# A change to a kernel

A Trainium2 kernel in raw Bass. Each change is traced through the code before it is run; then its result is given, and at the end why.

## The inputs

From the reference program:

~~~python
kernel_name = 'mk_xattn_ffn_d1_seqx_r2_876ec2'
~~~

The reference program's inputs, by name, type and shape:

~~~text
x: float32 [4, 1024, 512]
ctx_1024: float32 [4, 2048, 512]
mask_BxS_bf1: bool [4, 1024]
L0_xattn_W_q: float32 [512, 512]
L0_xattn_W_k: float32 [512, 512]
L0_xattn_W_v: float32 [512, 512]
L0_xattn_W_o: float32 [512, 512]
L0_ffn_rhs: float32 [512, 512]
~~~

## The kernel

This version passes the check below. Parts that the changes do not touch are left out, as marked.

~~~python
import math
from contextlib import ExitStack
import concourse.bass as bass
from concourse import mybir
F32, F32R, BF16, U8, I32 = mybir.dt.float32, mybir.dt.float32r, mybir.dt.bfloat16, mybir.dt.uint8, mybir.dt.int32
ALU, ACT, AX = mybir.AluOpType, mybir.ActivationFunctionType, mybir.AxisListType
B, SQ, SK, D, H = 4, 1024, 2048, 512, 16
DH = D // H
G = 4
P = 128
KC = D // P
QB = 512
KT = SK // P
STEPS = 2 * KT
LAG = 2
RING = 4
CTX_HALF = 256
ROWS = 256
EPS = 1e-5
ROUND = 1.5 * 2 ** 23
CLIP = 50.0
SAFE_NORMS = 0.96 * CLIP * CLIP * DH
CREDIT = 1
THIRDS = 3
BOTH = {
# ... lines 26 to 38 left out
FIRST_BATCH = {**BOTH, 4: [("K", 0, 3)], 6: [], 7: [("V", 0, 0, 0)], 12: [], 13: [("load_x", 1), ("V", 0, 1, 2), ("split", 1)], 14: [("X", 0)]}
ENDING = {
# ... lines 41 to 45 left out
ENDING_LAST = {
# ... lines 47 to 68 left out
    def add(slot, *events):
        plan[slot] = list(events) + plan[slot]
# ... lines 71 to 83 left out
PIECES = "KVXQOTFNRU"
SOON = "KQXNOF"
STAGE_C = ("O", "T", "F", "orows", "load_xr", "quant", "whole", "out")
AHEAD = (("load_raw", 2), ("split", 2))
PER_BATCH = ("N", "bound", "flag")
DIRECT = (14, 15)
D_BANK = 6
ROW_TILES = 3
PAIRS = {"O": (1, 3, 10), "norm": (2, 4, 11), "quant": (3, 5, 12), "whole": (4, 6, 13), "T": (5, 7, 14), "F": (6, 9, 15)}
class Segment:
    def __init__(self, s, a, b, c, prev, batch, part):
        self.s, self.a, self.b, self.c = s, a, b, c
        self.prev = prev
        self.batch, self.part = batch, part
        self.last_a = a and batch == B - 2 and part == G - 1
        self.final = b and not a
        self.halves = [((2 * part + h) % G, part // 2) if self.final else (part, h) for h in range(2)]
        plan = {} if not a else {**(BOTH if c else FIRST_BATCH), **(ENDING_LAST if part == G - 1 else ENDING)} if b else alone(s)
        self.plan = {slot: [p for p in events if self.keeps(p)] for slot, events in plan.items()}
        self.direct = DIRECT if self.final or self.last_a else ()
        self.added = [kt for kt in range(KT) if kt not in self.direct]
        self.adds = len(self.added) - 1
    def keeps(self, p):
        if p[0] in STAGE_C:
            return self.c
        if p[0] in PER_BATCH:
            return self.a and self.part == G - 1
        return self.a and not (self.last_a and p in AHEAD)
    def at(self, slot):
        return self.plan.get(slot, [])
    def pieces(self, slot):
        return [p for p in self.at(slot) if p[0] in PIECES]
    def count(self, *kinds):
        return sum(p[0] in kinds and not (p[0] in "VO" and p[-1]) for slot in range(STEPS) for p in self.at(slot))
    def has(self, *event):
        return sum(p == event for slot in range(STEPS) for p in self.at(slot))
    def opens(self, p):
        return self.part == 0 and (p[0] == "Q" or p[1] == 0)
    def tiles(self):
        out = []
        for slot in range(STEPS):
            for p in self.pieces(slot):
                if p[0] not in "VO" or p[-1] == 0:
                    out.append(p[:-1] if p[0] in "VO" else p)
        return out
    def nth(self, *tile):
        ended = [p[:-1] if p[0] in "VO" else p for slot in range(STEPS) for p in self.pieces(slot) if p[0] not in "VO" or p[-1] == THIRDS - 1]
        return ended.index(tile) + 1
    def adds_to(self, kt):
        return max(self.added.index(kt), 1) if kt in self.added else None
SEGMENTS = []
# ... lines 135 to 139 left out
FIRST_B, FIRST_C = (min(s for s, g in enumerate(SEGMENTS) if on(g)) for on in (lambda g: g.b, lambda g: g.c))
for before, segment in zip(SEGMENTS, SEGMENTS[1:]):
    segment.before = before
EVACUATED = {"K": "lo_done", "Q": "lo_done", "X": "lo_done", "V": "v_copied", "O": "x1_done", "T": "qT_copied", "F": "y_scaled",
             "N": "norms_read", "R": "scale_copied", "U": "rhs_copied"}
class Tile:
    def __init__(self, seg, key, bank, done, before):
        self.s, self.key, self.bank = seg.s, key, bank
        self.freed = EVACUATED[key[0]]
        self.done = done
        self.before = before
def lay_out_tiles():
    last, table, ring = {}, {}, 0
    for seg in SEGMENTS:
        done, turn = {}, 0
# ... lines 155 to 167 left out
TILES = lay_out_tiles()
LAST_ALONE = {this.bank: this for this in TILES.values() if not SEGMENTS[this.s].b}
LAST_BOTH = {this.bank: this for this in TILES.values() if SEGMENTS[this.s].b}
STAGED = 12
COUNTS = {
# ... lines 173 to 199 left out
    def __init__(self, sems, s):
        self.sems, self.s = sems, s
    def per(self, name, seg):
        if callable(COUNTS[name]):
            return COUNTS[name](seg)
        a, b, c = COUNTS[name]
        return a * seg.a + b * seg.b + c * seg.c
    def wait_alone(self, eng, name, k):
        self.wait(eng, name, k)
        eng.sem_inc(self.sems["waits_alone"], 1)
    def wait(self, eng, name, k):
        value = CREDIT + sum(self.per(name, g) for g in SEGMENTS[:self.s]) + k
        if value >= 1:
            eng.wait_ge(self.sems[name], value)
def program(nc, x, ctxT, mask, wqT, wkT, wvT, woT, rhsT, out):
    es = ExitStack()
    with es:
        def sb(name, shape, dt=F32):
            return es.enter_context(nc.sbuf_tensor(name, shape, dt))
        def pb(name, shape, dt=F32):
            return es.enter_context(nc.psum_tensor(name, shape, dt))
        def sem(name):
            return es.enter_context(nc.semaphore(name))
        k_parts = nc.dram_tensor("k_parts", (B * G, 2, P, SK), F32).ap()
        q_parts = nc.dram_tensor("q_parts", (B * G, 2, P, SQ), F32).ap()
        v_parts = nc.dram_tensor("v_parts", (B * G, P, KT, P), F32).ap()
        o_parts = nc.dram_tensor("o_parts", (B * G, 2, P, SQ), F32).ap()
        recip_row = nc.dram_tensor("recip_row", (G, QB), F32).ap()
        w_hi = {n: sb(f"w{n}_hi", [P, KC, D], F32R) for n in "qkvo"}
        w_lo = {n: sb(f"w{n}_lo", [P, KC, D], F32R) for n in "qkvo"}
        rhs_q = sb("rhs_q", [P, KC, D], BF16)
        rhs_scale = sb("rhs_scale", [P, D])
        ident = sb("ident", [P, P])
# ... lines 233 to 241 left out
        probs = sb("probs", [P, RING, G, QB])
        acc = sb("acc", [P, G, QB])
        raw = sb("raw", [P, KC, CTX_HALF])
        ctx_hi = sb("ctx_hi", [P, KC, CTX_HALF], F32R)
        ctx_lo = sb("ctx_lo", [P, KC, CTX_HALF], F32R)
# ... lines 247 to 253 left out
        normed = sb("normed", [P, D])
# ... lines 255 to 286 left out
        def stage_of(seg, n):
            hi, lo, bufs = (stage_hi, stage_lo, 2) if seg.b else (stages_alone[:, 0], stages_alone[:, 1], 4)
            return hi[:, n % bufs, :], lo[:, n % bufs, :], n % bufs, n // bufs
        class Buffers:
            def __init__(self, seg, t):
                self.raw, self.hi, self.lo, self.x_in = raw, ctx_hi, ctx_lo, x_in[:, :]
                if not seg.b and t % 2:
                    self.raw = alone_area[:, 0:KC * CTX_HALF].rearrange("p (k t) -> p k t", k=KC)
                    self.hi, self.lo = split_alone[:, 0], split_alone[:, 1]
                    self.x_in = alone_area[:, 2 * D:3 * D]
        scores = pb("scores", [P, 4, QB])
        wsum = pb("wsum", [P, QB])
        tile = pb("tile", [P, 3, QB])
        dsum = tile[:, D_BANK - 4, :]
        def bank_of(seg, key):
            bank = TILES[seg.s, key].bank
            return scores[:, bank, :] if bank < 4 else tile[:, bank - 4, :]
        names = list(COUNTS)
        sems = {n: sem(n) for n in names}
        sems["waits_alone"] = sem("waits_alone")
        w_loaded = {w: sem(f"w{w}_loaded") for w in "kvqo"}
        w_hi_done, w_done = sem("w_hi_done"), sem("w_done")
        rhs_loaded, mask_loaded, mask_done = sem("rhs_loaded"), sem("mask_loaded"), sem("mask_done")
        rhs_chain, rhs8_ready = sem("rhs_chain"), sem("rhs8_ready")
        const_made, diag_ready = sem("const_made"), sem("diag_ready")
        CHUNKS = [slice(0, 2), slice(2, KC)]
        staging = {w: probs[:, i, :, :] for i, w in enumerate("kvqo")}
        first_raw, first_wk = [sem(f"first_raw{n}") for n in range(2)], [sem(f"first_wk{n}") for n in range(2)]
        first_ctx_hi, first_ctx_split, first_wk_hi, first_wk_split = (sem("first_" + n) for n in ("ctx_hi", "ctx_split", "wk_hi", "wk_split"))
        block = es.enter_context(nc.Block())
        NCONST = 6
        def runs(body, between):
            for s, seg in enumerate(SEGMENTS):
                if s in (FIRST_B, FIRST_C):
                    between(Counter(sems, s))
                body(seg, Counter(sems, s))
        LAST = (B - 2) * SQ // P
        NROWS, FULL = 2 * SQ // P, ROW_TILES * G
# ... lines 325 to 329 left out
        end_bf = v_sb[:, :, :].rearrange("p a b -> p (a b)").bitcast(BF16).rearrange("p (u t d) -> p u t d", u=2, t=4)
        def f_x1(n):
            return (xr, x_in)[n % 2][:, :] if n < FULL else acc[:, n % 4, :]
        def f_n(n):
            return (normed, v_stage)[n % 2][:, :] if n < FULL else probs[:, 0, n % 4, :]
        def f_q8(n):
            return raw[:, n % 2, :].bitcast(BF16) if n < FULL else end_bf[:, 0, n % 4, :]
        def f_qT(n):
            return (raw[:, 2 + n % 2, :].bitcast(BF16) if n < FULL else end_bf[:, 1, n % 4, :]).rearrange("p (k t) -> p k t", k=KC)
        f_hi, f_lo = (w[:, :, :].rearrange("p k t -> p (k t)")[:, 0:QB] for w in (row_hi, row_lo))
        f_names = [f"{name}{n}" for name, count in (("x_loaded", 2), ("x_last", 4), ("y_stored", 2)) for n in range(count)] + [f"rows_loaded{n}" for n in range(7)] + \
            ["o_full", "x1_done", "chain", "var_ready", "rstd_ready", "shifted", "applied", "inv_ready", "rounded", "q8_ready", "t_full", "qT_copied", "f_full",
             "y_scaled", "y_added", "inverted", "normed", "hi_done", "lo_done"]
        fs = {n: sem("f_" + n) for n in f_names}
        at_end = Counter(sems, len(SEGMENTS))
        def one(ap, n):
            return ap[:, n % 4:n % 4 + 1]
        def row_tile(seg, pair, event):
            if seg.final and pair in PAIRS[event]:
                return ROW_TILES * seg.part + PAIRS[event].index(pair)
            return None
        def score_banks(seg, slot, pair):
            if not seg.final:
                return scores[:, 2 * pair:2 * pair + 2, :]
            turn = (2 * (STEPS * seg.part + slot) + pair) % 3
            return (scores[:, 0:2, :], scores[:, 2:4, :], tile[:, 0:2, :])[turn]
        def residual(dve, link, n, src):
            if n < FULL:
                dve.wait_ge(fs[f"x_loaded{n % 2}"], 16 * (n // 2 + 1))
            else:
                dve.wait_ge(fs[f"x_last{n % 4}"], 16)
            dve.wait_ge(fs["o_full"], n + 1)
            nc.vector.scalar_tensor_tensor(f_x1(n), src, mask_f[:, LAST + n:LAST + n + 1], f_x1(n), ALU.mult, ALU.add) \
                .then_inc(fs["x1_done"], 1)
            dve.wait_ge(fs["x1_done"], n + 1)
            link(nc.vector.bn_stats(f_stats[:, n % 4, :], f_x1(n)))
            link(nc.vector.bn_aggr(f_mean_var[:, n % 4, :], f_stats[:, n % 4, :]))
            nc.vector.tensor_scalar(one(f_var, n), f_mean_var[:, n % 4, 1:2], EPS, None, ALU.add).then_inc(fs["var_ready"], 1)
        def quantise(dve, link, n):
            link(nc.vector.tensor_reduce(one(f_amax, n), f_n(n), AX.X, ALU.max, apply_absolute_value=True))
            link(nc.vector.tensor_scalar(one(f_scale, n), one(f_amax, n), 1e-12, 1.0 / 127.0, ALU.max, ALU.mult))
            nc.vector.reciprocal(one(f_inv, n), one(f_scale, n)).then_inc(fs["inv_ready"], 1)
        def scale_rows(dve, n, src):
            dve.wait_ge(fs["f_full"], n + 1)
            nc.vector.scalar_tensor_tensor(f_n(n), src, one(f_scale, n), rhs_scale[:, :], ALU.mult, ALU.mult).then_inc(fs["y_scaled"], 1)
        def whole_rows(act, n):
            act.wait_ge(fs["inv_ready"], n + 1)
            nc.scalar.activation(f_n(n), f_n(n), ACT.Identity, bias=round_up[:, 0:1], scale=one(f_inv, n)).then_inc(fs["rounded"], 1)
            act.wait_ge(fs["rounded"], n + 1)
            if 2 <= n < FULL:
                act.wait_ge(fs["t_full"], n - 1)
            nc.scalar.activation(f_q8(n), f_n(n), ACT.Copy, bias=-ROUND).then_inc(fs["q8_ready"], 1)
        def copy_turned(act, n, src):
            act.wait_ge(fs["t_full"], n + 1)
            if 2 <= n < FULL:
                act.wait_ge(fs["f_full"], n - 1)
            nc.scalar.copy(f_qT(n), src[:, 0:QB // 2].bitcast(BF16).rearrange("p (k t) -> p k t", k=KC)).then_inc(fs["qT_copied"], 1)
        def turn_rows(pe, n, dst):
            pe.wait_ge(fs["q8_ready"], n + 1)
            for kc in range(KC):
                last = nc.tensor.transpose(dst[:, 0:QB // 2].bitcast(BF16)[:, kc * P:(kc + 1) * P], f_q8(n)[:, kc * P:(kc + 1) * P], ident_bf[:, :])
            last.then_inc(fs["t_full"], 1)
        def feed_forward(pe, n, dst):
            pe.wait_ge(fs["qT_copied"], n + 1)
            for kc in range(KC):
                last = nc.tensor.matmul(dst, f_qT(n)[:, kc, :], rhs_q[:, kc, :], start=(kc == 0), stop=(kc == KC - 1))
            last.then_inc(fs["f_full"], 1)
        def power_rows(pool, n):
            pool.wait_ge(fs["var_ready"], n + 1)
            nc.gpsimd.tensor_tensor(one(f_rstd, n), one(f_var, n), minus_half[:, :], ALU.pow).then_inc(fs["rstd_ready"], 1)
        def add_rows(eng, tensor_tensor, n):
            eng.wait_ge(fs["y_scaled"], n + 1)
            tensor_tensor(f_n(n), f_n(n), f_x1(n), ALU.add).then_inc(fs["y_added"], 1)
        def load_x_rows(sp, n):
            if n >= 2:
                sp.wait_ge(fs["y_added"], n - 1)
            sp.dma_start(f_x1(n), x[LAST + n, :, :]).then_inc(fs[f"x_loaded{n % 2}"], 16)
        def store_rows(sp, n):
            sp.wait_ge(fs["y_added"], n + 1)
            sp.dma_start(out[LAST + n, :, :], f_n(n)).then_inc(fs[f"y_stored{n % 2}"], 16)
        def load_o_rows(sp, block, heads, cols, done):
            j, at = (B - 2 + block // 2) * G, block % 2 * QB
            for part in range(2):
                sp.dma_start(f_rows[block][part][:, heads, cols].bitcast(F32),
                             o_parts[j + heads.start:j + heads.stop, part, :, at + cols.start:at + cols.stop].rearrange("g p t -> p g t")) \
                    .then_inc(fs[done], 16)
        def last_rows_sync(sp):
            at_end.wait_alone(sp, "acc_summed", 0)
            for n in range(FULL, NROWS):
                sp.dma_start(f_x1(n), x[LAST + n, :, :]).then_inc(fs[f"x_last{n % 4}"], 16)
            for n in range(FULL - 1, NROWS):
                store_rows(sp, n)
            for n in range(2):
                sp.wait_ge(fs[f"y_stored{n}"], 16 * NROWS // 2)
            at_end.wait_alone(sp, "y_stored", 0)
            at_end.wait_alone(sp, "o_stored", -32)
        def last_rows_tensor(pe):
            at_end.wait(pe, "exp_done", 0)
            def project(n, chunks, stat):
                for kc in chunks:
                    for part, w in ((0, w_hi["o"]), (1, w_hi["o"]), (0, w_lo["o"])):
                        last = nc.tensor.matmul(scores[:, n % 4, :], stat(part, kc), w[:, kc, :],
                                                start=(kc == 0 and part == 0 and w is w_hi["o"]), stop=(kc == KC - 1 and w is w_lo["o"]))
                return last
            def turn(n):
                if n >= FULL + 2:
                    pe.wait_ge(fs["qT_copied"], n - 1)
                turn_rows(pe, n, tile[:, n % 2, :])
            for n in range(FULL, NROWS):
                if n == FULL:
                    pe.wait_ge(fs["rows_loaded3"], 32)
                project(n, (0, 1), lambda part, kc: f_rows[3][part][:, kc, n % 4 * P:(n % 4 + 1) * P])
                if n == FULL:
                    pe.wait_ge(fs["rows_loaded4"], 32)
                project(n, (2,), lambda part, kc: f_rows[3][part][:, kc, n % 4 * P:(n % 4 + 1) * P])
                pe.wait_ge(fs["lo_done"], n - FULL + 1)
                project(n, (KC - 1,), lambda part, kc: (f_hi, f_lo)[part][:, n % 4 * P:(n % 4 + 1) * P]).then_inc(fs["o_full"], 1)
                if n == NROWS - 2:
                    turn(FULL)
            for n in range(FULL, NROWS):
                if n > FULL:
                    turn(n)
                if n >= FULL + 2:
                    pe.wait_ge(fs["y_scaled"], n - 1)
                elif n == FULL:
                    pe.wait_ge(fs["normed"], NROWS - FULL)
                feed_forward(pe, n, (wsum[:, :], dsum)[n % 2])
        def last_rows_scalar(act):
            for n in range(NROWS - FULL):
                act.wait_ge(fs["normed"], n + 1)
                nc.scalar.copy(f_hi[:, n * P:(n + 1) * P], sums[:, n * P:(n + 1) * P]).then_inc(fs["hi_done"], 1)
            for n in range(FULL, NROWS):
                act.wait_ge(fs["shifted"], n - FULL + 1)
                nc.scalar.activation(f_n(n), f_x1(n), ACT.Identity, bias=one(f_var, n), scale=one(f_rstd, n)).then_inc(fs["applied"], 1)
                if n > FULL:
                    copy_turned(act, n - 1, tile[:, (n - 1) % 2, :])
                whole_rows(act, n)
            copy_turned(act, NROWS - 1, tile[:, (NROWS - 1) % 2, :])
        def last_rows_vector(dve, link):
# ... lines 469 to 471 left out
            for n in range(count):
                nc.vector.reciprocal(denoms[:, n * P:(n + 1) * P], dsum[:, n * P:(n + 1) * P]).then_inc(fs["inverted"], 1)
            at_end.wait(dve, "step_summed", 0)
            at_end.wait(dve, "acc_summed", 0)
            def low(n):
                dve.wait_ge(fs["hi_done"], n + 1)
                nc.vector.tensor_tensor(f_lo[:, n * P:(n + 1) * P], sums[:, n * P:(n + 1) * P], f_hi[:, n * P:(n + 1) * P].bitcast(F32), ALU.subtract) \
                    .then_inc(fs["lo_done"], 1)
            for n in range(count):
                dve.wait_ge(fs["inverted"], n + 1)
                nc.vector.tensor_tensor(sums[:, n * P:(n + 1) * P], wsum[:, n * P:(n + 1) * P], denoms[:, n * P:(n + 1) * P], ALU.mult) \
                    .then_inc(fs["normed"], 1)
                if n:
                    low(n - 1)
# ... lines 486 to 491 left out
                    quantise(dve, link, n - 1)
                if n < NROWS:
                    dve.wait_ge(fs["rstd_ready"], n + 1)
                    nc.vector.tensor_scalar(one(f_var, n), one(f_rstd, n), f_mean_var[:, n % 4, 0:1], -1.0, ALU.mult, ALU.mult).then_inc(fs["shifted"], 1)
                if n >= FULL + 2:
                    scale_rows(dve, n - 2, (wsum[:, :], dsum)[n % 2])
        def last_rows_gpsimd(pool):
            for n in range(FULL, NROWS + 2):
                if n < NROWS:
                    power_rows(pool, n)
                if n >= FULL + 2:
                    add_rows(pool, nc.gpsimd.tensor_tensor, n - 2)
        def load_k(eng, j, quarter):
            src = k_parts[j, :, :, quarter * 4 * P:(quarter + 1) * 4 * P]
            for part in range(2):
                for twice in range(2):
                    at = 64 * twice + 32 * part
                    eng.dma_start(k_stack[at:at + DH, quarter, :, :].bitcast(F32),
                                 src[part].rearrange("(h d) t -> d h t", d=DH)).then_inc(sems[f"k_loaded{quarter}"], 16)
        def load_q(eng, j, qb, half=None):
            src, at = q_parts[j, :, :, qb * QB:(qb + 1) * QB], qb if half is None else half
            for r in range(4):
                eng.dma_start(q_stack[DH * r:DH * r + DH, at, :, :].bitcast(F32),
                             src[r // 2].rearrange("(h d) t -> d h t", d=DH)).then_inc(sems[f"q_loaded{at}"], 16)
        @block.sync
        def _(sp):
            def load_weight(w, src):
                sp.dma_start(staging[w], src).then_inc(w_loaded[w], 16)
            for n, chunks in enumerate(CHUNKS):
                sp.dma_start(raw[:, chunks, :], ctxT[0, :, chunks, 0:CTX_HALF]).then_inc(first_raw[n], 16)
                sp.dma_start(staging["k"][:, chunks, :], wkT[:, chunks, :]).then_inc(first_wk[n], 16)
            for n in names:
                sp.sem_inc(sems[n], CREDIT)
            sp.sem_inc(sems["raw_loaded0"], 16)
            sp.dma_start(Buffers(SEGMENTS[0], 1).raw, ctxT[0, :, :, CTX_HALF:2 * CTX_HALF]).then_inc(sems["raw_loaded1"], 16)
            load_weight("v", wvT)
            def load_last():
                sp.dma_start(rhs_raw[:, :, :], rhsT).then_inc(rhs_loaded, 16)
                sp.dma_start(mask_u8[:, :], mask).then_inc(mask_loaded, 16)
            def load_v(j, quarter):
                sp.dma_start(v_sb[:, 4 * quarter:4 * quarter + 4, :], v_parts[j, :, 4 * quarter:4 * quarter + 4, :]) \
                    .then_inc(sems[f"v_loaded{quarter}"], 16)
            def load_orows(b, c):
                for part, dst in ((0, row_hi), (1, row_lo)):
                    sp.dma_start(dst[:, :, :].bitcast(F32),
                                 o_parts[(b - 1) * G:b * G, part, :, c * ROWS:(c + 1) * ROWS].rearrange("g p t -> p g t")) \
                        .then_inc(sems["orows_loaded"], 16)
            def all_parts_stored(ct, *others):
                for n in [f"{part}_stored{n}" for part in ("hi", "lo") for n in range(4)] + list(others):
                    ct.wait_alone(sp, n, 0)
# ... lines 542 to 607 left out
            def first_rows(seg, ct):
                ct.wait_alone(sp, "y_added", 2)
                load_x_rows(sp, 0)
                ct.wait_alone(sp, "tile_full", seg.nth("Q", 3))
                ct.wait_alone(sp, "o_stored", 32)
                load_o_rows(sp, 0, slice(0, G), slice(0, P), "rows_loaded0")
                load_x_rows(sp, 1)
                load_o_rows(sp, 0, slice(0, G), slice(P, QB), "rows_loaded5")
            def iteration(seg, ct):
# ... lines 617 to 619 left out
                for slot in range(STEPS):
# ... lines 621 to 679 left out
                    for p in seg.pieces(slot):
# ... lines 681 to 683 left out
                        if kind in "KQ":
# ... lines 685 to 689 left out
                            for part, ready, src, stored in ((0, "hi_done", hi, f"hi_stored{n}"), (1, "lo_done", lo, f"lo_stored{n}")):
                                ct.wait_alone(sp, ready, seen_hi)
                                sp.dma_start(dst[(b + 1) * G + m, part, :, at:at + width], src.bitcast(F32)).then_inc(sems[stored], 16)
                            stage += 1
                        if kind == "V" and p[3] == THIRDS - 1:
# ... lines 695 to 708 left out
                if seg.last_a:
                    first_rows(seg, ct)
            last_rows_sync(sp)
        @block.tensor
        def _(pe):
            pe.wait_ge(const_made, NCONST)
            def three_passes(dst, stat, mov, third, by_chunk=False):
                (sh, sl), (mh, ml) = stat, mov
                todo = [(kc, s, m) for kc in range(KC) for s, m in ((sh, mh), (sl, mh), (sh, ml))]
                size = len(todo) // THIRDS
                lo, hi = (0, len(todo)) if third is None else (third * size, (third + 1) * size)
                for n in range(lo, hi):
                    kc, s, m = todo[n]
                    if by_chunk and n in (0, len(todo) // 2):
                        pe.wait_ge(first_ctx_split, 2 * n // len(todo) + 1)
                        pe.wait_ge(first_wk_split, 2 * n // len(todo) + 1)
                    last = nc.tensor.matmul(dst, s(kc), m(kc), start=(n == 0), stop=(n == len(todo) - 1))
                return last
            def freed(tile_before):
                Counter(sems, tile_before.s).wait(pe, tile_before.freed, tile_before.done)
            rows_x = [None]
            last_d = [None]
            def body(seg, ct):
                def scores_of(n):
                    qb, kt = divmod(n, KT)
                    if kt == 0:
                        ct.wait(pe, f"q_loaded{qb}", 64)
                    if qb == 0 and kt % 4 == 0:
                        ct.wait(pe, f"k_loaded{kt // 4}", 64)
                    for pair in range(2):
                        ct.wait(pe, "exp_done", 2 * n + pair - 1)
                        for h in (2 * pair, 2 * pair + 1):
                            last = nc.tensor.matmul(scores[:, h, :], k_stack[:, kt // 4, h, (kt % 4) * P:(kt % 4 + 1) * P],
                                                    q_stack[:, qb, h, :], start=True, stop=True)
                        last.then_inc(sems["scores_full"], 1)
# ... lines 744 to 756 left out
                def denoms_of(n):
# ... lines 758 to 763 left out
                    elif n < 0:
                        pe.wait_ge(fs["y_scaled"], ROW_TILES * seg.part)
                    else:
                        pe.wait_ge(fs["qT_copied"], ROW_TILES * seg.part + 2)
# ... lines 768 to 778 left out
                def piece(slot, p):
# ... lines 780 to 787 left out
                        if this.bank == D_BANK:
                            if seg.b:
                                ct.wait(pe, "denoms_copied", int(slot > KT))
                            last_d[0] = this
                    ctx = Buffers(seg, p[1]) if kind in "KVX" else None
                    very_first = seg.s == 0 and p == ("K", 0, 0)
                    if seg.s == 0 and kind in "KVQ" and not very_first:
                        pe.wait_ge(w_done, "KVQ".index(kind) + 1)
                    if kind == "K":
                        _, hf, m = p
                        if not very_first:
                            ct.wait(pe, "ctx_split", hf + 1)
                        cols = slice(m * P, (m + 1) * P)
# ... lines 801 to 837 left out
                    elif kind == "N":
                        ct.wait(pe, "maxed", seg.count("K", "Q"))
                        for m in range(KC):
                            nc.tensor.matmul(dst[0:H, 0:P], head_sum[:, m, :], kmax[:, m, :], start=(m == 0), stop=(m == KC - 1))
# ... lines 842 to 873 left out
                def final_rows(pair):
                    n = row_tile(seg, pair, "O")
                    if n is not None:
# ... lines 877 to 881 left out
                        else:
                            pe.wait_ge(fs["y_scaled"], n)
                        hi, lo = f_rows[n // 4]
                        rows = slice(n % 4 * P, (n % 4 + 1) * P)
                        three_passes(dsum, (lambda kc: hi[:, kc, rows], lambda kc: lo[:, kc, rows]),
                                     (lambda kc: w_hi["o"][:, kc, :], lambda kc: w_lo["o"][:, kc, :]), None).then_inc(fs["o_full"], 1)
                    n = row_tile(seg, pair, "T")
                    if n is not None:
                        if n % ROW_TILES == 0:
                            pe.wait_ge(fs["x1_done"], n + 2)
                        elif n % ROW_TILES == 1:
                            pe.wait_ge(fs["y_scaled"], n)
                        turn_rows(pe, n, dsum)
                    n = row_tile(seg, pair, "F")
# ... lines 896 to 926 left out
            def between(ct):
                if ct.s == FIRST_B:
                    for bank in range(4):
                        freed(LAST_ALONE[bank])
                    return
                pe.wait_ge(w_done, 4)
            runs(body, between)
            last_rows_tensor(pe)
        @block.scalar
        def _(act):
            def weight_hi(i, w):
                act.wait_ge(w_loaded[w], 16)
                nc.scalar.copy(w_hi[w][:, :, :], probs[:, i, :, :]).then_inc(w_hi_done, 1)
            for n, chunks in enumerate(CHUNKS):
                act.wait_ge(first_raw[n], 16)
                nc.scalar.copy(ctx_hi[:, chunks, :], raw[:, chunks, :]).then_inc(first_ctx_hi, 1)
                act.wait_ge(first_wk[n], 16)
                nc.scalar.copy(w_hi["k"][:, chunks, :], probs[:, 0, chunks, :]).then_inc(first_wk_hi, 1)
            for t in range(2):
                act.dma_start(Buffers(SEGMENTS[0], t).x_in, x[t, :, :]).then_inc(sems[f"x_loaded{t % 2}"], 16)
            act.dma_start(staging["q"], wqT).then_inc(w_loaded["q"], 16)
            act.sem_inc(w_hi_done, 1)
            act.sem_inc(sems["ctx_hi_done"], 1)
            def between(ct):
                if ct.s == FIRST_B:
                    act.wait_ge(w_done, 4)
            def body(seg, ct):
# ... lines 954 to 967 left out
                def work(p):
                    kind = p[0]
                    if kind == "split":
# ... lines 971 to 976 left out
                        buffers = Buffers(seg, hf)
                        nc.scalar.copy(buffers.hi[:, :, :], buffers.raw[:, :, :]).then_inc(sems["ctx_hi_done"], 1)
                    elif kind == "weight":
                        weight_hi(p[1], "kvqo"[p[1]])
                    elif kind == "whole":
                        ct.wait(act, "rounded", p[1] + 1)
                        ct.wait(act, "tile_full", seg.nth("F", 0) if p[1] else 0)
                        nc.scalar.activation(q8[:, :], normed[:, :], ACT.Copy, bias=-ROUND).then_inc(sems["q8_ready"], 1)
                def evacuate(p):
                    nonlocal hi, v, stage
# ... lines 987 to 992 left out
                    if kind in "KQ":
                        to, _, n, before = stage_of(seg, stage)
                        ct.wait(act, f"hi_stored{n}", 16 * before)
                        ct.wait(act, "lo_done", max(hi - 1, 0))
                        nc.scalar.copy(to, src[:, 0:ROWS]).then_inc(sems["hi_done"], 1)
                        ct.wait(act, "hi_done", hi + 1)
                        ct.wait(act, "maxed", stage - 1)
                        nc.scalar.activation(squares[:, stage % 2, :], to.bitcast(F32), ACT.Square).then_inc(sems["squared"], 1)
                        stage += 1
                        hi += 1
                    elif kind == "X":
                        nc.scalar.copy(row_hi[:, :, p[1] % 2 * P:(p[1] % 2 + 1) * P], src.rearrange("p (k t) -> p k t", k=KC)).then_inc(sems["hi_done"], 1)
                        hi += 1
                    elif kind == "V":
                        ct.wait(act, "v_stored", 16 * v)
                        nc.scalar.copy(v_stage[:, :], src).then_inc(sems["v_copied"], 1)
                        v += 1
                    elif kind == "T":
                        nc.scalar.copy(qT, src[:, 0:QB // 2].bitcast(BF16).rearrange("p (k t) -> p k t", k=KC)).then_inc(sems["qT_copied"], 1)
                    elif kind == "R":
                        nc.scalar.copy(rhs_scale[:, :], src).then_inc(sems["scale_copied"], 1)
                    else:
                        nc.scalar.copy(rhs_q[:, :, p[1] * P:(p[1] + 1) * P], src[:, 0:QB // 2].bitcast(BF16).rearrange("p (k n) -> p k n", k=KC)) \
                            .then_inc(sems["rhs_copied"], 1)
                def half_done(k):
                    def denoms_out():
                        ct.wait(act, "denoms_full", k)
                        nc.scalar.copy(denoms[:, :], dsum).then_inc(sems["denoms_copied"], 1)
                    ct.wait(act, "o_stored", 32 * (k - 1))
                    direct = (seg if k else seg.before).direct
                    if direct:
                        denoms_out()
                    ct.wait(act, "step_summed", KT * k)
                    nc.scalar.copy(sums[:, :], wsum[:, :]).then_inc(sems["sums_copied"], 1)
                    if not direct:
                        denoms_out()
                for even in range(0, STEPS, 2):
# ... lines 1030 to 1064 left out
                    for first, k, on in ((0, 0, seg.prev), (KT, 1, seg.b)):
                        if on and seg.b and even == first + 10:
                            ct.wait(act, "attn_normed", k)
                            nc.scalar.copy(o_hi, sums[:, :]).then_inc(sems["attn_hi"], 1)
            runs(body, between)
            last_rows_scalar(act)
        @block.vector
        def _(dve):
            chain = [0]
            def link(ins):
                chain[0] += 1
                ins.then_inc(rhs_chain, 1)
                dve.wait_ge(rhs_chain, chain[0])
            rows_chain = [0]
            def link_rows(ins):
                rows_chain[0] += 1
                ins.then_inc(fs["chain"], 1)
                dve.wait_ge(fs["chain"], rows_chain[0])
# ... lines 1083 to 1087 left out
            for h in range(G):
                for g in range(G):
                    link(nc.vector.memset(head_sum[DH * h:DH * h + DH, g, g * G + h:g * G + h + 1], 1.0))
            def weight_lo(i, w):
                dve.wait_ge(w_hi_done, i + 1)
                nc.vector.tensor_tensor(w_lo[w][:, :, :], probs[:, i, :, :], w_hi[w][:, :, :].bitcast(F32), ALU.subtract).then_inc(w_done, 1)
            for n, chunks in enumerate(CHUNKS):
                dve.wait_ge(first_ctx_hi, n + 1)
                nc.vector.tensor_tensor(ctx_lo[:, chunks, :], raw[:, chunks, :], ctx_hi[:, chunks, :].bitcast(F32), ALU.subtract).then_inc(first_ctx_split, 1)
                dve.wait_ge(first_wk_hi, n + 1)
                nc.vector.tensor_tensor(w_lo["k"][:, chunks, :], probs[:, 0, chunks, :], w_hi["k"][:, chunks, :].bitcast(F32), ALU.subtract) \
                    .then_inc(first_wk_split, 1)
            dve.wait_ge(first_ctx_split, 2)
            dve.sem_inc(sems["ctx_split"], 1)
            dve.wait_ge(first_wk_split, 2)
            dve.sem_inc(w_done, 1)
            def prepare(n):
                if n == 0:
                    dve.wait_ge(rhs_loaded, 16)
                    link(nc.vector.tensor_reduce(w_amax[:, :], rhs_raw[:, :, :], AX.X, ALU.max, apply_absolute_value=True))
                    link(nc.vector.tensor_scalar(w_scale[:, :], w_amax[:, :], 1e-12, 1.0 / 127.0, ALU.max, ALU.mult))
                elif n == 1:
                    dve.wait_ge(const_made, NCONST)
                    for c in range(KC):
                        nc.vector.tensor_scalar(scale_diag[:, c * P:(c + 1) * P], ident[:, :], w_scale[:, c:c + 1], None, ALU.mult).then_inc(diag_ready, 1)
                    link(nc.vector.reciprocal(w_inv[:, :], w_scale[:, :]))
                    dve.wait_ge(mask_loaded, 16)
                    nc.vector.tensor_copy(mask_f[:, :], mask_u8[:, :]).then_inc(mask_done, 1)
                else:
                    c = n - 2
                    link(nc.vector.tensor_scalar(rhs_raw[:, c, :], rhs_raw[:, c, :], w_inv[:, c:c + 1], ROUND, ALU.mult, ALU.add))
                    nc.vector.tensor_scalar(rhs_q8[c], rhs_raw[:, c, :], ROUND, None, ALU.subtract).then_inc(rhs8_ready, 1)
            def between(ct):
                if ct.s == FIRST_C:
                    dve.wait_ge(mask_done, 1)
                    ct.wait(dve, "scale_copied", 0)
            def body(seg, ct):
                links = adds = lo = stage = var = folded = 0
                def link2(ins):
                    nonlocal links
                    links += 1
                    ins.then_inc(sems["dve_chain"], 1)
                    ct.wait(dve, "dve_chain", links)
                def layer_stats(src, u):
                    nonlocal var
                    link2(nc.vector.bn_stats(stats[:, :], src))
                    dve.sem_inc(sems["waits_alone"], 1)
                    link2(nc.vector.bn_aggr(mean_var[:, u, :], stats[:, :]))
                    ct.wait(dve, "rstd_ready", var)
                    nc.vector.tensor_scalar(var_eps[:, u:u + 1], mean_var[:, u, 1:2], EPS, None, ALU.add).then_inc(sems["var_ready"], 1)
                    var += 1
                def row_work(p):
# ... lines 1140 to 1161 left out
                    elif kind == "flag":
                        ct.wait(dve, "bound_gathered", 16)
                        nc.vector.tensor_reduce(all_safe[:, :], safe_row[:, :], AX.X, ALU.min).then_inc(sems["flag_ready"], 1)
                    elif kind == "quant":
                        ct.wait(dve, "rstd_ready", var)
# ... lines 1167 to 1189 left out
                            .then_inc(sems["lo_done"], 1)
# ... lines 1191 to 1200 left out
                                                row_hi[:, :, cols].bitcast(F32), ALU.subtract).then_inc(sems["lo_done"], 1)
# ... lines 1202 to 1217 left out
                            .then_inc(sems["y_scaled"], 1)
# ... lines 1219 to 1233 left out
                def invert(even):
                    for first, k, on in ((0, 0, seg.prev and seg.b), (KT, 1, seg.b)):
                        if on and even == first + 2:
                            ct.wait(dve, "denoms_spread", 16 * k)
                            nc.vector.reciprocal(recip_c[:, :], den_c[:, :]).then_inc(sems["recips_ready"], 1)
                def normalise(even):
                    for first, k, on in ((0, 0, seg.prev and seg.b), (KT, 1, seg.b)):
                        if on and even == first + 8:
                            ct.wait(dve, "recips_loaded", 16 * k)
                            ct.wait(dve, "sums_copied", k)
                            nc.vector.tensor_tensor(sums[:, :], sums[:, :], denoms[:, :], ALU.mult).then_inc(sems["attn_normed"], 1)
                        if on and even == first + 12:
                            ct.wait(dve, "attn_hi", k)
                            nc.vector.tensor_tensor(sums[:, :], sums[:, :], o_hi.bitcast(F32), ALU.subtract).then_inc(sems["attn_split"], 1)
# ... lines 1248 to 1283 left out
                                        nc.vector.tensor_tensor(normed[:, :], normed[:, :], xr[:, :], ALU.add).then_inc(sems["y_added"], 1)
# ... lines 1285 to 1296 left out
        def _(pool):
            nc.gpsimd.memset(ident[:, :], 0.0).then_inc(const_made, 1)
            nc.gpsimd.memset(ident_bf[:, :], 0.0).then_inc(const_made, 1)
            pool.wait_ge(const_made, 5)
            nc.gpsimd.affine_select(out=ident[:, :], in_=ident[:, :], compare_op=ALU.not_equal, fill=1.0,
                                    base=0, pattern=[[-1, P]], channel_multiplier=1)
            nc.gpsimd.affine_select(out=ident_bf[:, :], in_=ident_bf[:, :], compare_op=ALU.not_equal, fill=1.0,
                                    base=0, pattern=[[-1, P]], channel_multiplier=1).then_inc(const_made, 1)
            lo_exp, hi_exp = math.exp(-CLIP), math.exp(CLIP)
            def iteration(seg, ct, clip):
                var = 0
                def power(u):
                    nonlocal var
                    var += 1
                    ct.wait(pool, "var_ready", var)
                    nc.gpsimd.tensor_tensor(rstd[:, u:u + 1], var_eps[:, u:u + 1], minus_half[:, :], ALU.pow).then_inc(sems["rstd_ready"], 1)
                for slot in range(STEPS):
                    if clip:
                        for pair in range(2):
                            now = probs[:, slot % RING, 2 * pair:2 * pair + 2, :]
                            ct.wait(pool, "exp_done", 2 * slot + pair + 1)
                            nc.gpsimd.tensor_scalar(now, now, hi_exp, lo_exp, ALU.min, ALU.max).then_inc(sems["probs_ready"], 1)
                    for p in seg.at(slot):
                        if p[0] == "stats" or p[0] == "O" and p[2] == THIRDS - 1:
                            power(0 if p[0] == "stats" else 1)
                    if slot % 2:
                        n = row_tile(seg, slot // 2, "norm")
                        if n is not None:
                            power_rows(pool, n)
            def body(seg, ct):
                if not seg.b:
                    iteration(seg, ct, False)
                    return
                ct.wait_alone(pool, "flag_ready", 0)
                is_safe = pool.value_load(all_safe[0:1, 0:1], min_val=0, max_val=1)
                with pool.If(is_safe == 0):
                    iteration(seg, ct, True)
                with pool.Else():
                    pool.sem_inc(sems["probs_ready"], 2 * STEPS)
                    iteration(seg, ct, False)
            runs(body, lambda ct: None)
            last_rows_gpsimd(pool)
def kernel(**inputs):
# ... lines 1340 to 1342 left out
    def chunks(w):
        return np.ascontiguousarray(w.reshape(KC, P, D).transpose(1, 0, 2))
# ... lines 1345 to 1354 left out
    args = {n: nc.dram_tensor(n, a.shape, mybir.dt.from_np(a.dtype), kind="ExternalInput").ap() for n, a in arrays.items()}
    y = nc.dram_tensor("y", (B * SQ // P, P, D), F32, kind="ExternalOutput").ap()
# ... lines 1357 to 1360 left out
~~~

## The check

Each version is built for the chip and then run in the instruction-level simulator with its race detector on. The run must end, and the outputs must be finite and agree with the reference within bounds. A version can fail by a data race, a semaphore race, a deadlock, NaN or inf, wrong values, a read of memory that it has not written, or a refusal by the build. The simulator fills memory that was never written with NaN and refuses most reads of bytes that still belong to an earlier tile. The race detector takes semaphore waits and drains, with what follows from them, as order. Queue order serves between TensorE's matmuls and transposes, except in the row-tile case below; on another engine it does not order a compute instruction's write after an earlier compute instruction's read, whatever the distance. It also counts as data races, when nothing orders them, two engines on one PSUM bank and 32-partition quadrant, reads included; two matmuls from different row tiles of one tiling mode into one bank and quadrant; and two Pool instructions in which different Q7 cores both read or both write the same 16 partitions, the cores being counted from each operand's start partition. A wait on an engine's compute instruction covers its earlier compute instructions. Most reads of SBUF or PSUM bytes last written under another tensor's name are refused, padding included.

## Change 1, to the kernel above

~~~diff
--- before.py
+++ after.py
@@ -310,8 +310,9 @@
         rhs_chain, rhs8_ready = sem("rhs_chain"), sem("rhs8_ready")
         const_made, diag_ready = sem("const_made"), sem("diag_ready")
         CHUNKS = [slice(0, 2), slice(2, KC)]
+        WIDTHS = [slice(0, P), slice(P, 2 * P), slice(2 * P, D)]
         staging = {w: probs[:, i, :, :] for i, w in enumerate("kvqo")}
-        first_raw, first_wk = [sem(f"first_raw{n}") for n in range(2)], [sem(f"first_wk{n}") for n in range(2)]
+        first_raw, first_wk = [sem(f"first_raw{n}") for n in range(2)], [sem(f"first_wk{n}") for n in range(3)]
         first_ctx_hi, first_ctx_split, first_wk_hi, first_wk_split = (sem("first_" + n) for n in ("ctx_hi", "ctx_split", "wk_hi", "wk_split"))
         block = es.enter_context(nc.Block())
         NCONST = 6
@@ -423,6 +424,9 @@
                 sp.wait_ge(fs[f"y_stored{n}"], 16 * NROWS // 2)
             at_end.wait_alone(sp, "y_stored", 0)
             at_end.wait_alone(sp, "o_stored", -32)
+        def keep_warm(dst, count):
+            for _ in range(count):
+                nc.tensor.matmul(dst[:, 0:P], ident[:, :], ident[:, :], start=True, stop=True)
         def last_rows_tensor(pe):
             at_end.wait(pe, "exp_done", 0)
             def project(n, chunks, stat):
@@ -444,16 +448,16 @@
                 project(n, (2,), lambda part, kc: f_rows[3][part][:, kc, n % 4 * P:(n % 4 + 1) * P])
                 pe.wait_ge(fs["lo_done"], n - FULL + 1)
                 project(n, (KC - 1,), lambda part, kc: (f_hi, f_lo)[part][:, n % 4 * P:(n % 4 + 1) * P]).then_inc(fs["o_full"], 1)
-                if n == NROWS - 2:
-                    turn(FULL)
             for n in range(FULL, NROWS):
-                if n > FULL:
-                    turn(n)
+                turn(n)
+                keep_warm(scores[:, 0, :], 4)
                 if n >= FULL + 2:
                     pe.wait_ge(fs["y_scaled"], n - 1)
                 elif n == FULL:
                     pe.wait_ge(fs["normed"], NROWS - FULL)
                 feed_forward(pe, n, (wsum[:, :], dsum)[n % 2])
+                if n < NROWS - 1:
+                    keep_warm(scores[:, 0, :], 4)
         def last_rows_scalar(act):
             for n in range(NROWS - FULL):
                 act.wait_ge(fs["normed"], n + 1)
@@ -495,11 +499,13 @@
                     nc.vector.tensor_scalar(one(f_var, n), one(f_rstd, n), f_mean_var[:, n % 4, 0:1], -1.0, ALU.mult, ALU.mult).then_inc(fs["shifted"], 1)
                 if n >= FULL + 2:
                     scale_rows(dve, n - 2, (wsum[:, :], dsum)[n % 2])
+                if n == NROWS + 1:
+                    add_rows(dve, nc.vector.tensor_tensor, n - 2)
         def last_rows_gpsimd(pool):
             for n in range(FULL, NROWS + 2):
                 if n < NROWS:
                     power_rows(pool, n)
-                if n >= FULL + 2:
+                if FULL + 2 <= n < NROWS + 1:
                     add_rows(pool, nc.gpsimd.tensor_tensor, n - 2)
         def load_k(eng, j, quarter):
             src = k_parts[j, :, :, quarter * 4 * P:(quarter + 1) * 4 * P]
@@ -519,7 +525,7 @@
                 sp.dma_start(staging[w], src).then_inc(w_loaded[w], 16)
             for n, chunks in enumerate(CHUNKS):
                 sp.dma_start(raw[:, chunks, :], ctxT[0, :, chunks, 0:CTX_HALF]).then_inc(first_raw[n], 16)
-                sp.dma_start(staging["k"][:, chunks, :], wkT[:, chunks, :]).then_inc(first_wk[n], 16)
+            sp.dma_start(staging["k"][:, :, WIDTHS[2]], wkT[:, :, WIDTHS[2]]).then_inc(first_wk[2], 16)
             for n in names:
                 sp.sem_inc(sems[n], CREDIT)
             sp.sem_inc(sems["raw_loaded0"], 16)
@@ -712,6 +718,7 @@
         @block.tensor
         def _(pe):
             pe.wait_ge(const_made, NCONST)
+            keep_warm(wsum[:, :], 12)
             def three_passes(dst, stat, mov, third, by_chunk=False):
                 (sh, sl), (mh, ml) = stat, mov
                 todo = [(kc, s, m) for kc in range(KC) for s, m in ((sh, mh), (sl, mh), (sh, ml))]
@@ -721,7 +728,7 @@
                     kc, s, m = todo[n]
                     if by_chunk and n in (0, len(todo) // 2):
                         pe.wait_ge(first_ctx_split, 2 * n // len(todo) + 1)
-                        pe.wait_ge(first_wk_split, 2 * n // len(todo) + 1)
+                        pe.wait_ge(first_wk_split, 1)
                     last = nc.tensor.matmul(dst, s(kc), m(kc), start=(n == 0), stop=(n == len(todo) - 1))
                 return last
             def freed(tile_before):
@@ -791,7 +798,9 @@
                             last_d[0] = this
                     ctx = Buffers(seg, p[1]) if kind in "KVX" else None
                     very_first = seg.s == 0 and p == ("K", 0, 0)
-                    if seg.s == 0 and kind in "KVQ" and not very_first:
+                    if seg.s == 0 and kind == "K" and p[1] == 0:
+                        pe.wait_ge(first_wk_split, min(p[2] + 1, 3))
+                    elif seg.s == 0 and kind in "KVQ":
                         pe.wait_ge(w_done, "KVQ".index(kind) + 1)
                     if kind == "K":
                         _, hf, m = p
@@ -937,11 +946,14 @@
             def weight_hi(i, w):
                 act.wait_ge(w_loaded[w], 16)
                 nc.scalar.copy(w_hi[w][:, :, :], probs[:, i, :, :]).then_inc(w_hi_done, 1)
-            for n, chunks in enumerate(CHUNKS):
-                act.wait_ge(first_raw[n], 16)
-                nc.scalar.copy(ctx_hi[:, chunks, :], raw[:, chunks, :]).then_inc(first_ctx_hi, 1)
+            for n in range(2):
+                act.dma_start(staging["k"][:, :, WIDTHS[n]], wkT[:, :, WIDTHS[n]]).then_inc(first_wk[n], 16)
+            for n, cols in enumerate(WIDTHS):
+                if n < 2:
+                    act.wait_ge(first_raw[n], 16)
+                    nc.scalar.copy(ctx_hi[:, CHUNKS[n], :], raw[:, CHUNKS[n], :]).then_inc(first_ctx_hi, 1)
                 act.wait_ge(first_wk[n], 16)
-                nc.scalar.copy(w_hi["k"][:, chunks, :], probs[:, 0, chunks, :]).then_inc(first_wk_hi, 1)
+                nc.scalar.copy(w_hi["k"][:, :, cols], probs[:, 0, :, cols]).then_inc(first_wk_hi, 1)
             for t in range(2):
                 act.dma_start(Buffers(SEGMENTS[0], t).x_in, x[t, :, :]).then_inc(sems[f"x_loaded{t % 2}"], 16)
             act.dma_start(staging["q"], wqT).then_inc(w_loaded["q"], 16)
@@ -1091,15 +1103,17 @@
             def weight_lo(i, w):
                 dve.wait_ge(w_hi_done, i + 1)
                 nc.vector.tensor_tensor(w_lo[w][:, :, :], probs[:, i, :, :], w_hi[w][:, :, :].bitcast(F32), ALU.subtract).then_inc(w_done, 1)
-            for n, chunks in enumerate(CHUNKS):
-                dve.wait_ge(first_ctx_hi, n + 1)
-                nc.vector.tensor_tensor(ctx_lo[:, chunks, :], raw[:, chunks, :], ctx_hi[:, chunks, :].bitcast(F32), ALU.subtract).then_inc(first_ctx_split, 1)
+            for n, cols in enumerate(WIDTHS):
+                if n < 2:
+                    dve.wait_ge(first_ctx_hi, n + 1)
+                    nc.vector.tensor_tensor(ctx_lo[:, CHUNKS[n], :], raw[:, CHUNKS[n], :], ctx_hi[:, CHUNKS[n], :].bitcast(F32), ALU.subtract) \
+                        .then_inc(first_ctx_split, 1)
                 dve.wait_ge(first_wk_hi, n + 1)
-                nc.vector.tensor_tensor(w_lo["k"][:, chunks, :], probs[:, 0, chunks, :], w_hi["k"][:, chunks, :].bitcast(F32), ALU.subtract) \
+                nc.vector.tensor_tensor(w_lo["k"][:, :, cols], probs[:, 0, :, cols], w_hi["k"][:, :, cols].bitcast(F32), ALU.subtract) \
                     .then_inc(first_wk_split, 1)
             dve.wait_ge(first_ctx_split, 2)
             dve.sem_inc(sems["ctx_split"], 1)
-            dve.wait_ge(first_wk_split, 2)
+            dve.wait_ge(first_wk_split, 3)
             dve.sem_inc(w_done, 1)
             def prepare(n):
                 if n == 0:
~~~

### Trace

1. The diff in order.
 - Adds `WIDTHS` (columns 0:128, 128:256, 256:512); `first_wk` becomes three semaphores.
 - Adds `keep_warm(dst, count)`: matmuls of fp32 `ident` into `dst[:, 0:P]`.
 - `last_rows_tensor`: `turn(FULL)` moves behind all projections; `keep_warm(scores[:, 0, :], 4)` runs after each turn and after each feed forward but the last.
 - `last_rows_vector`: at n = NROWS + 1, `add_rows(dve, ..., n - 2)`. `last_rows_gpsimd`: its adds stop before NROWS + 1. Touched: `f_n`, `f_x1`, `y_scaled`, `y_added`.
 - SP loads only the third width of wk; ACT loads the first two.
 - PE: 12 warm matmuls into `wsum` at the start; the waits on `first_wk_split` change.
 - ACT and DVE split wk by columns, three increments each on `first_wk_hi` and `first_wk_split`.

2. The wk loads. `staging["k"]` is `probs[:, 0, :, :]`, 4 x 512 per partition. SP writes columns 256:512, ACT's queue writes 0:128 and 128:256, so the three DMAs are disjoint and together cover the row. Each has its own semaphore, and ACT does `act.wait_ge(first_wk[n], 16)` before it copies those columns. DVE waits `first_wk_hi` >= n + 1 for n = 0, 1, 2 and then subtracts the same columns. All bytes are written before they are read.

3. Counts on the ctx side. ACT increments `first_ctx_hi` at n = 0 and 1 only, and DVE waits for 1 and 2 under the same `if n < 2`. DVE increments `first_ctx_split` twice and `first_wk_split` three times. `dve.wait_ge(first_wk_split, 3)` comes before `dve.sem_inc(w_done, 1)`, so `w_done` still stands for the whole of wk. No cycle: ACT's third trip waits only for `first_wk[2]`.

4. Does PE read a column of wk too early? Piece ("K", 0, m) uses columns m*128 to (m+1)*128. For m = 0 the wait is 1, for m = 1 it is 2, for m = 2 and 3 it is `min(p[2] + 1, 3)` = 3, and the third width holds columns 256:512. Every width covers all four chunks kc, so `first_wk_split` >= 1 is enough for the second half of the very first piece; `first_ctx_split` >= 2 still guards its ctx chunks. K pieces with p[1] = 1 take the `elif` and wait `w_done` >= 1. Closed by these thresholds.

5. The warm matmuls at the start. `pe.wait_ge(const_made, NCONST)` asks for 6; the sixth increment is on the second `affine_select`, and a wait on it covers the earlier one that finishes `ident`. `ident` is SBUF fp32 [128, 128]; the output is 128 fp32 columns in one PSUM bank, legal as the Trainium skill's PSUM page describes (one matmul output within a 2 KiB bank). `wsum` is not given out by `bank_of`, which returns only `scores` and `tile`. The printed reads of `wsum` by ACT come behind `step_summed`. `sums_of` is left out, so its start flags are not seen; TensorE queue order places its matmuls behind these.

6. Can the warm matmuls at the end meet a reader of `scores` bank 0? NROWS = 16, FULL = 12. `project(n, ...)` writes bank n % 4: rows 12, 13, 14, 15 in banks 0, 1, 2, 3. The first `keep_warm` follows `turn(12)`, whose `turn_rows` waits `q8_ready` >= 13. That value follows `rounded`, `inv_ready`, the row's quantise and the residual of row 12, which is what consumes the projection. Rows 13 to 15 are in other banks, so their residual reads may overlap the warm matmuls without a collision. Parts of `last_rows_vector` are left out; the printed writes leave bank 0 to row 12 alone.

7. Does moving `turn(12)` close a cycle? Projection 15 waits `lo_done` >= 4, which needs `hi_done` 4 from ACT's first loop, ahead of any `copy_turned`. ACT's `copy_turned(12)` waits `t_full` >= 13, reached once the projections are issued. DVE's `scale_rows(12)` needs `f_full` 13, and feed forward 12 stood behind projection 15 before as well. The exact place of `low(3)` is in left-out lines, but no printed wait makes it depend on the turn. `turn(14)` waits `qT_copied` >= 13 and `turn(15)` waits 14, so the two tile banks are free. Feed forward 12 into `wsum` keeps its wait on `normed` >= 4. No deadlock shows.

8. The moved add, DVE side. At n = 17 DVE runs `scale_rows(dve, 15, ...)`, then `add_rows(dve, nc.vector.tensor_tensor, 15)`: wait `y_scaled` >= 16, add `f_n(15)` and `f_x1(15)`, increment `y_added`. All operands are SBUF fp32, and the wait covers the same-engine read after write. Data for row 15 is sound.

9. The moved add, Pool side. Pool does n = 14: row 12, n = 15: row 13, n = 16: row 14, and nothing at n = 17. So `y_added` goes 13, 14, 15 by Pool and the sixteenth comes from DVE. Question: is DVE's increment ordered behind Pool's add of row 14?

10. Pool's row 14 add waits `y_scaled` >= 15, given by `scale_rows(14)` on DVE at n = 16. DVE then goes to n = 17 and waits `f_full` >= 16. Feed forward 15 on PE waits `y_scaled` >= 14, `q8_ready` >= 16 and `qT_copied` >= 16; none of these comes from Pool's adds. `power_rows(15)` is Pool's last input to that chain, and it precedes the adds of rows 13 and 14 on Pool's queue. No printed wait by DVE, PE or ACT here is on `y_added`. The two increments are therefore unordered.

11. Who waits on it? SP runs `store_rows` for n = 11 to 15 with `sp.wait_ge(fs["y_added"], n + 1)`. For row 14 the threshold is 15. With Pool at 14 (rows 0 to 13 counted), DVE's add of row 15 can raise it to 15 while Pool's add of row 14 is unfinished. The wait can be met by two different increments, and the store of `f_n(14)` could then read beside Pool's write. The same holds for row 13 with threshold 14, if Pool lags by two. The threshold of 16 for row 15 needs both engines and is safe.

12. Could an earlier change of incrementing engine excuse this? Pool's add of row 12 waits `y_scaled` >= 13, behind DVE's work on earlier rows, so an older DVE increment would be ordered there. Row 15 on DVE has no matching wait on Pool.

13. Weighing. The wk split, the warm matmuls and the moved turn close on their waits. The shared `y_added` is faulty by structure: unordered increments from Pool and DVE can meet SP's wait for 15. The data race on `f_n(14)` is its consequence and may not show on the timing run; the ambiguous wait is there on every schedule. The forecast is a semaphore race.

Verdict before the run: it fails with a semaphore race (chance of passing: 8 in 100).

### Result

The version failed with a semaphore race.

~~~text
SemaphoreRace: DVE (I-25016) increments semaphore 220:f_y_added from 15 to 16 and is not ordered after SP (I-3421)'s wait for it >= 14, which can be met by Pool (I-27567) (incremented it to 14) and also by this update: on hardware the wait may pass after either.
~~~

## Trying a fix

Steps 9 to 11 found this fault. SP (I-3421) waits for `f_y_added` >= 14 to store row 13. Pool (I-27567) raises it to 14, and DVE's (I-25016) row 15 increment could stand in. DVE must first wait for the fifteen earlier increments; the add itself may stay on DVE.

~~~diff
--- before.py
+++ after.py
@@ -501,4 +501,5 @@
                     scale_rows(dve, n - 2, (wsum[:, :], dsum)[n % 2])
                 if n == NROWS + 1:
+                    dve.wait_ge(fs["y_added"], n - 2)
                     add_rows(dve, nc.vector.tensor_tensor, n - 2)
         def last_rows_gpsimd(pool):
~~~

At n = 17 the new wait asks for 15, the increments of rows 0 to 14. DVE's increment then follows everything that SP's waits for 14 and 15 count. No cycle arises: Pool's row 14 add needs only `y_scaled` >= 15, which DVE gave at n = 16. The main risk is a hidden second fault, perhaps around the early warm matmuls or in left-out tail lines; the printed waits speak against one. Chance of passing: 88 in 100.

The patched version passed the check.

The run confirms that the added wait for 15 closes the fault and deadlocks nothing; the patched version was not run on a chip. It cures: DVE's increment now follows Pool's add of row 14. It gives up the overlap of the last two adds. "DVE must first wait" is too strong: a semaphore of row 15's own, with `store_rows` waiting on it for that row, would serve too.

## Why change 1 failed

An increment that a wait for at least a count did not count is safe if it is ordered after that wait, or after the increments that the wait counted; DVE's had neither order. Before the change Pool made the adds of rows 12 to 15, so their increments came from one engine in row order.

A chip is open to harm too, since the code lets SP's DMA start before Pool's add; how often that timing occurs was not measured.

The trace in hindsight. The forecast before the first run was right, and steps 9 to 11 decided it. Step 11 gives threshold 15 first and 14 second; recounted, both are ambiguous. Threshold 13 is safe, because Pool's add of row 12 precedes `power_rows(15)`, which DVE's last add depends on. Step 5 left the start flags of `sums_of` unseen, and steps 6 and 7 rested partly on left-out lines of `last_rows_vector`. The patched version keeps the warm matmuls, the wk split and the moved turn and passes the check, which settles those doubts for the simulator only.

To carry over. When one of a series of additions moves to another engine but keeps the shared counting semaphore, check for each threshold waited on that every increment it does not count is ordered after that wait or after the increments that it counts; here an order through `power_rows(15)` covered row 12 but not rows 13 and 14.
